# A change to a kernel

A Trainium2 kernel in Tile. Each change is traced through the code before it is run; then its result is given, and at the end why.

## The kernel

This version passes the check below. Parts that the changes do not touch are left out, as marked.

~~~python
import math
from contextlib import ExitStack
import concourse.bass as bass
import concourse.tile as tile
from concourse import mybir
from concourse.bass import ds
from concourse.masks import make_identity
from concourse._compat import with_exitstack
F32 = mybir.dt.float32
BF16 = mybir.dt.bfloat16
I32 = mybir.dt.int32
AF = mybir.ActivationFunctionType
ALU = mybir.AluOpType
AX = mybir.AxisListType
D = 256
H = 8
C = D // H
ED = 64
# ... lines 19 to 32 stand in the diff
    nc = tc.nc
    N = a["x"].shape[0]
    B = a["dst"].shape[0]
    NBLK = N // NB
    assert NBLK * NB == N
    PSUM = bass.MemoryType.PSUM
    dram = ctx.enter_context(tc.tile_pool(name="dram", bufs=1, space=bass.MemoryType.DRAM))
    const = ctx.enter_context(tc.tile_pool(name="const", bufs=1))
    kv_d = dram.tile([N, 2 * D], F32, name="kv_d")
    q_d = dram.tile([N + W, 5 * D // 2], F32, name="q_d")
    rn_d = dram.tile([N, 2 * D], F32, name="rn_d")
    at_d = dram.tile([N, D], F32, name="at_d")
    ident = const.tile([128, 128], F32, name="ident")
    make_identity(nc, ident)
    ident_h = const.tile([128, 128], BF16, name="ident_h")
    nc.vector.tensor_copy(ident_h, ident)
    eps = const.tile([128, 1], F32, name="eps")
    nc.vector.memset(eps, EPS)
    def layernorm(pool, dst, src, n):
        st = pool.tile([NB, n, 6], F32, name="ln_st")
        mv = pool.tile([NB, n, 2], F32, name="ln_mv")
        for j in range(n):
            nc.vector.bn_stats(st[:, j, :], src[:, j, :])
        for j in range(n):
            nc.vector.bn_aggr(mv[:, j, :], st[:, j, :])
        rs = pool.tile([NB, n], F32, name="ln_rs")
        nc.scalar.activation(rs, mv[:, :, 1], AF.Sqrt, bias=eps[:NB])
        nc.vector.reciprocal(rs, rs)
# ... lines 61 to 81 stand in the diff
            n = min(128, B - g * 128)
# ... lines 83 to 100 stand in the diff
            for t in range(T):
                tp = lkp.tile([128, 2, 128], F32, name="tp")
# ... lines 103 to 133 stand in the diff
        nc.vector.memset(ones, 1.0)
# ... lines 135 to 181 stand in the diff
        nc.vector.memset(zq, 0.0)
        nc.sync.dma_start(q_d[N : N + W, :], zq)
        for b in range(NBLK):
            rows = slice(b * NB, (b + 1) * NB)
            xt = p1.tile([NB, 1, D], F32, name="xt")
            nc.sync.dma_start(xt[:, 0, :], a["x"][rows, :])
            rn = p1.tile([NB, 2, D], F32, name="rn")
            layernorm(p1, rn[:, 1:2, :], xt, 1)
            tp = p1_tr.tile([128, 2, NB], F32, name="tp")
            for k in range(2):
                nc.tensor.transpose(tp[:, k, :], rn[:, 1, k * 128 : (k + 1) * 128], ident[:NB, :NB])
            xT = p1.tile([128, 2, NB], F32, name="xT")
            nc.scalar.copy(xT, tp)
            qs = p1_mm.tile([NB, 2 * D], F32, name="qs")
            kv = p1_mm.tile([NB, 2 * D], F32, name="kv")
            for ps, c0 in ((qs, 0), (kv, 2 * D)):
                for k in range(2):
                    nc.tensor.matmul(ps, xT[:, k, :], wp[:, k, c0 : c0 + 2 * D], start=(k == 0), stop=(k == 1))
            qt = p1.tile([NB, 5 * D // 2], F32, name="qt")
            nc.vector.scalar_tensor_tensor(qt[:, 0:D], qs[:, 0:D], scale, bp[:, 0:D], op0=ALU.mult, op1=ALU.add)
            nc.vector.tensor_tensor(rn[:, 0, :], qs[:, D:], bp[:, D : 2 * D], ALU.add)
            kvt = p1.tile([NB, 2 * D], F32, name="kvt")
            nc.vector.tensor_tensor(kvt, kv, bp[:, 2 * D :], ALU.add)
            q3 = qt[:, D:].bitcast(BF16)
            nc.scalar.copy(q3[:, 0:D], qt[:, 0:D])
            qr = p1.tile([NB, D], F32, name="qr")
            nc.gpsimd.tensor_tensor(qr, qt[:, 0:D], q3[:, 0:D], ALU.subtract)
            nc.scalar.copy(q3[:, D : 2 * D], qr)
            nc.gpsimd.tensor_tensor(q3[:, 2 * D :], qr, q3[:, D : 2 * D], ALU.subtract)
            nc.scalar.dma_start(q_d[rows, :], qt)
# ... lines 212 to 224 stand in the diff
        web = fc.tile([128, H // 2, 2 * C], F32, name="web")
        nc.vector.memset(web, 0.0)
        for i in range(2):
            nc.sync.dma_start(web[i * ED : (i + 1) * ED, :, i * C : (i + 1) * C],
                              a["weT"].rearrange("d (j i c) -> i d j c", i=2, c=C)[i])
        K = ED + H + W
        v1 = fc.tile([128, H], F32, name="v1")
        nc.gpsimd.iota(v1, pattern=[[1, H]], base=ED, channel_multiplier=-1, allow_small_or_imprecise_dtypes=True)
        nc.vector.tensor_scalar(v1, v1, 0.0, None, op0=ALU.is_equal)
# ... lines 234 to 253 stand in the diff
                tc.tile_pool(name="f_o", bufs=1, space=PSUM) as f_o, \
                tc.tile_pool(name="f_g", bufs=1, space=PSUM) as f_g:
# ... lines 256 to 354 stand in the diff
                if 0 <= i - 1 < B:
                    soft(i - 1)
                if 0 <= i - 2 < B:
                    gather(i - 2)
        with tc.tile_pool(name="fm", bufs=2) as fm, tc.tile_pool(name="fm_ps", bufs=2, space=PSUM) as fmp:
            for b in range(NBLK):
                A = fm.tile([NB, 2, H * PR], F32, name="A")
                for s in range(2):
                    nc.gpsimd.indirect_dma_start(out=A[:, s, :], out_offset=None, in_=part_d.rearrange("r h w -> r (h w)"),
                                                 in_offset=bass.IndirectOffsetOnAxis(ap=idp[:NB, b, s : s + 1], axis=0))
                A4 = A.rearrange("p s (h w) -> p s h w", w=PR)
                nm = fm.tile([NB, H], F32, name="nm")
                nc.vector.tensor_tensor(nm, A4[:, 0, :, PR - 1], A4[:, 1, :, PR - 1], ALU.min)
                w = fm.tile([NB, 2, H], F32, name="w")
                nc.vector.tensor_tensor(w, nm.rearrange("p (o h) -> p o h", o=1).to_broadcast([NB, 2, H]),
                                        A4[:, :, :, PR - 1], ALU.subtract)
                nc.scalar.activation(w, w, AF.Exp)
                ws = fm.tile([NB, 2, H], F32, name="ws")
                nc.vector.tensor_tensor(ws, w, A4[:, :, :, PR - 2], ALU.mult)
                den = fm.tile([NB, H], F32, name="den")
# ... lines 375 to 403 stand in the diff
        nodes = gen.tile([128, NBLK, 2], F32, name="nodes")
        with tc.tile_pool(name="rng", bufs=1) as rng, tc.tile_pool(name="rng_ps", bufs=1, space=PSUM) as rps:
            G = (B + 127) // 128
            FAR = float(2 * B + 2)
            dmin = rng.tile([128, G], F32, name="dmin")
            dmax = rng.tile([128, G], F32, name="dmax")
            nc.vector.memset(dmin, 1.0e9)
            nc.vector.memset(dmax, -1.0e9)
            for g in range(G):
                n = min(128, B - g * 128)
                dt = rng.tile([128, BE], I32, name="dt", bufs=2)
                nc.sync.dma_start(dt[:n], a["dst"][g * 128 : g * 128 + n, :])
                nc.vector.tensor_reduce(dmin[:n, g : g + 1], dt[:n], AX.X, ALU.min)
                nc.vector.tensor_reduce(dmax[:n, g : g + 1], dt[:n], AX.X, ALU.max)
            nc.gpsimd.iota(nodes[:, :, 0], pattern=[[NB, NBLK]], base=0, channel_multiplier=1,
                           allow_small_or_imprecise_dtypes=True)
            nc.gpsimd.iota(nodes[:, :, 1], pattern=[[NB, NBLK]], base=0, channel_multiplier=0,
                           allow_small_or_imprecise_dtypes=True)
            first = rng.tile([128, NBLK], F32, name="first")
            nc.vector.tensor_copy(first, nodes[:, :, 1])
            last = rng.tile([128, NBLK], F32, name="last")
            nc.vector.tensor_scalar(last, first, float(NB - 1), None, op0=ALU.add)
            num = rng.tile([128, G], F32, name="num")
            nc.gpsimd.iota(num, pattern=[[128, G]], base=0, channel_multiplier=1,
                           allow_small_or_imprecise_dtypes=True)
            num_f = rng.tile([128, G], F32, name="num_f")
            nc.vector.tensor_scalar(num_f, num, FAR, None, op0=ALU.subtract)
            num_1 = rng.tile([128, G], F32, name="num_1")
            nc.vector.tensor_scalar(num_1, num, 1.0, None, op0=ALU.add)
            lo = rng.tile([128, NBLK], F32, name="lo")
            hi = rng.tile([128, NBLK], F32, name="hi")
            nc.vector.memset(lo, FAR)
            nc.vector.memset(hi, 0.0)
            for g in range(G):
                gs = slice(g, g + 1)
                ge = rng.tile([128, NBLK], F32, name="ge", bufs=2)
                nc.vector.tensor_scalar(ge, last, dmin[:, gs], None, op0=ALU.is_ge)
                hit = rng.tile([128, NBLK], F32, name="hit", bufs=2)
# ... lines 442 to 447 left out
            for i, (v, op) in enumerate(((lo, ALU.min), (hi, ALU.max))):
                tp = rps.tile([NBLK, 128], F32, name="tp")
                nc.tensor.transpose(tp, v, ident)
                nc.vector.tensor_reduce(lh[:, i : i + 1], tp, AX.X, op)
            row = rng.tile([1, 2, NBLK], F32, name="row")
            for i in range(2):
                tp = rps.tile([1, NBLK], F32, name="tr")
# ... lines 455 to 459 left out
        with tc.tile_pool(name="p2c", bufs=1) as p2c, tc.tile_pool(name="p2l", bufs=2) as p2l, \
                tc.tile_pool(name="p2", bufs=2) as p2, \
                tc.tile_pool(name="ps_eq", bufs=2, space=PSUM) as ps_eq, \
                tc.tile_pool(name="ps_mx", bufs=2, space=PSUM) as ps_mx, \
                tc.tile_pool(name="ps_1", bufs=1, space=PSUM) as ps_1:
# ... lines 465 to 467 left out
            sf = p2c.tile([2 * H, H], F32, name="sf")
            nc.vector.tensor_tensor(sf, ident[: 2 * H, 0:H], ident[: 2 * H, H : 2 * H], ALU.add)
            nc.vector.tensor_copy(sel, sf.rearrange("p (h o) -> p h o", o=1).to_broadcast([2 * H, H, NB]))
            iota = p2c.tile([128, NB], F32, name="iota")
            nc.gpsimd.iota(iota, pattern=[[1, NB]], base=0, channel_multiplier=0,
                           allow_small_or_imprecise_dtypes=True)
# ... lines 474 to 478 left out
            with tc.For_i(0, NBLK, 1) as b:
# ... lines 480 to 486 left out
                def load(pipe, iv):
                    i = nc.s_assert_within(lo_b + iv, 0, B - 1)
                    sd = pipe.intermediate_tile([128, 2, T], I32, name="sd")
                    ea = pipe.intermediate_tile([128, T, ED], F32, name="ea")
                    dr = pipe.intermediate_tile([NB, BE], I32, name="dr")
                    kv = pipe.intermediate_tile([128, T, 2, D], F32, name="kv")
                    nc.sync.dma_start(sd, a["sd"][ds(i, 1)].rearrange("o p s t -> (o p) s t"))
                    nc.scalar.dma_start(dr, a["dst"][ds(i, 1), :].to_broadcast([NB, BE]))
                    nc.sync.dma_start(ea, a["edge"][ds(i, 1)].rearrange("o p t d -> (o p) t d"))
                    for t in range(T):
                        nc.gpsimd.indirect_dma_start(
                            out=kv[:, t].rearrange("p s d -> p (s d)"), out_offset=None, in_=kv_d,
                            in_offset=bass.IndirectOffsetOnAxis(ap=sd[:, 0, t : t + 1], axis=0))
                    return sd, ea, dr, kv
                def score(pipe, iv, loaded):
                    sd, ea, dr, kv = loaded
                    toN = pipe.intermediate_tile([NB, T, 128], F32, name="toN")
                    nc.vector.tensor_scalar(toN, dr.rearrange("n (e t) -> n t e", t=T), blk[:NB, 0:1], None,
                                            op0=ALU.is_equal)
                    off = pipe.intermediate_tile([NB, T * 128], BF16, name="off")
                    nc.vector.tensor_scalar(off, toN.rearrange("n t e -> n (t e)"), 1.0, -NEG,
                                            op0=ALU.subtract, op1=ALU.mult)
# ... lines 509 to 511 left out
                    nc.vector.tensor_tensor(
                        toE, ids.rearrange("p (o n) -> p o n", o=1).to_broadcast([128, T, NB]),
                        dc.rearrange("p (t o) -> p t o", o=1).to_broadcast([128, T, NB]), ALU.is_equal)
                    aT_ps = ps_1.tile([ED, T, 128], F32, name="aT_ps")
                    for t in range(T):
                        nc.tensor.transpose(aT_ps[:, t, :], ea[:, t, :], ident)
                    aT = p2.tile([ED, T, 128], F32, name="aT")
                    nc.scalar.copy(aT, aT_ps)
                    e_sb = p2.tile([128, T, D], F32, name="e_sb")
                    prod = p2.tile([128, T, D], F32, name="prod")
                    for t in range(T):
                        eq = ps_eq.tile([128, 2, D], F32, name="eq")
                        nc.tensor.matmul(eq[:, 0, :], aT[:, t, :], we, start=True, stop=True)
# ... lines 525 to 537 stand in the diff
                    split = p2.tile([128, T, 2, H], BF16, name="split")
                    nc.vector.tensor_copy(split[:, :, 0, :], al)
                    nc.vector.tensor_tensor(split[:, :, 1, :], al, split[:, :, 0, :], ALU.subtract)
                    alT_ps = ps_1.tile([2 * H, T, 128], BF16, name="alT_ps")
                    for t in range(T):
                        nc.tensor.transpose(alT_ps[:, t, :], split[:, t].rearrange("p s h -> p (s h)"), ident_h)
                    alT = p2.tile([2 * H, T * 128], BF16, name="alT")
                    nc.scalar.copy(alT, alT_ps.rearrange("p t e -> p (t e)"))
                    mn = p2.tile([NB, H], F32, name="mn")
                    for h in range(H):
# ... lines 548 to 550 left out
                        nc.vector.tensor_tensor_reduce(junk, mx, off, 1.0, m[:, h : h + 1], ALU.add, ALU.max,
# ... lines 552 to 554 left out
                    nc.scalar.activation(c, c, AF.Exp)
# ... lines 556 to 560 left out
                    nc.vector.tensor_tensor(sh, al, me, ALU.subtract)
                    wv = p2.tile([128, T * H, C + 1], F32, name="wv")
                    nc.scalar.activation(wv[:, :, C], sh.rearrange("p t h -> p (t h)"), AF.Exp)
                    nc.gpsimd.tensor_tensor(wv[:, :, 0:C], ve.rearrange("p t (h c) -> p (t h) c", c=C),
                                            wv[:, :, C : C + 1].to_broadcast([128, T * H, C]), ALU.mult)
                    ag = ps_1.tile([NB, H * (C + 1)], F32, name="ag")
# ... lines 567 to 569 left out
                    nc.vector.tensor_tensor(acc, acc, c.rearrange("p (h o) -> p h o", o=1)
                                            .to_broadcast([NB, H, C + 1]), ALU.mult)
                    nc.vector.tensor_tensor(acc, acc, ag.rearrange("p (h c) -> p h c", c=C + 1), ALU.add)
# ... lines 573 to 576 left out
                at = p2.tile([NB, H, C], F32, name="at")
# ... lines 578 to 586 left out
    with tc.tile_pool(name="p3c", bufs=1) as p3c, tc.tile_pool(name="p3", bufs=2) as p3, \
            tc.tile_pool(name="p3_tr", bufs=2, space=PSUM) as p3_tr, \
            tc.tile_pool(name="p3_mm", bufs=2, space=PSUM) as p3_mm, \
            tc.tile_pool(name="p3_tk", bufs=2, space=PSUM) as p3_tk, \
            tc.tile_pool(name="p3_ex", bufs=1, space=PSUM) as p3_ex:
# ... lines 592 to 612 left out
        rows_sb = p3c.tile([NB, a["rows"].shape[1]], F32, name="rows_sb")
        nc.sync.dma_start(rows_sb, a["rows"].to_broadcast([NB, a["rows"].shape[1]]))
        row = {n: rows_sb[:, i * D : (i + 1) * D] for i, n in enumerate(ROWS[:-1])}
# ... lines 616 to 626 left out
        for b0 in range(0, NBLK, 2):
            n = min(2, NBLK - b0)
            M = n * NB
# ... lines 630 to 636 left out
            at = p3.tile([NB, n, D], F32, name="at", tag="at")
# ... lines 638 to 661 left out
                tp = p3_tr.tile([128, 2, M], F32, name="tp", tag="tp")
# ... lines 663 to 745 left out
                e1 = p3.tile([128, M], F32, name="e1", tag="e1")
# ... lines 747 to 761 left out
def kernel(**inputs):
# ... lines 763 to 768 left out
    N, E = v["x"].shape[0], v["src"].shape[0]
    B = -(-E // BE)
# ... lines 771 to 774 left out
    edge = np.zeros((B * BE, ED), v["edge_attr_64"].dtype)
# ... lines 776 to 779 left out
    rows = {**gnn, **ffn, "wb1": wb[:D], "wb2": wb[D : 2 * D], "wb3": wb[2 * D :]}
# ... lines 781 to 807 left out
~~~

## The check

Each version is built for the chip and then run in the instruction-level simulator with its race detector on. The run must end, and the outputs must be finite and agree with the reference within bounds. A version can fail by a data race, a semaphore race, a deadlock, NaN or inf, wrong values, a read of memory that it has not written, or a refusal by the build. The simulator fills memory that was never written with NaN and refuses most reads of bytes that still belong to an earlier tile. Tile gives a tile its slot at its first write; tiles of one tag take their slots in the order in which the code first writes them, while other ready work may be reordered; a deadlock over slots is found when the kernel is built.

## Change 1, to the kernel above

~~~diff
--- before.py
+++ after.py
@@ -19,14 +19,15 @@
 FF = 4 * D
 NE = 4
 NB = 125
-T = 3
+T = 4
 BE = 128 * T
 NEG = -1.0e30
 EPS = 1e-5
-W = 16
-GB = 8
+W = 8
+GQ = 4
 XW = 2 * D + ED + H + W
-PR = 2 * C + ED + 2
+PR = C + ED + 2
+KV_COLUMNS = [(0, 0, 512), (512, 512, 128), (768, 640, 64), (640, 704, 128), (832, 832, 192)]
 ROWS = ["ln1_g", "ln1_b", "ln2_g", "ln2_b", "b2", "sb3", "wb1", "wb2", "wb3", "gb"]
 @with_exitstack
 def gnn_moe_layer(ctx: ExitStack, tc: tile.TileContext, a: dict, out: bass.AP):
@@ -61,21 +62,30 @@
         for j in range(n):
             nc.vector.tensor_scalar(dst[:, j, :], src[:, j, :], mv[:, j, 0:1], rs[:, j : j + 1],
                                     op0=ALU.subtract, op1=ALU.mult)
-    NG = (B + GB - 1) // GB
+    NT = B * T
+    NG = (B + GQ - 1) // GQ
     tab = ctx.enter_context(tc.tile_pool(name="tab", bufs=1))
-    srcT = tab.tile([128, T, B], I32, name="srcT")
+    srcT = tab.tile([128, B, T], I32, name="srcT")
     relT = tab.tile([128, B, T], F32, name="relT")
     idq = tab.tile([128, NG], I32, name="idq")
     idp = tab.tile([128, NBLK, 2], I32, name="idp")
     jcol = tab.tile([128, 1], F32, name="jcol")
     flag = tab.tile([1, 1], I32, name="flag")
-    rel_d = dram.tile([B, T * 128], BF16, name="rel_d")
+    rel_d = dram.tile([T, B, 128], BF16, name="rel_d")
     with tc.tile_pool(name="lk", bufs=1) as lk, tc.tile_pool(name="lk2", bufs=2) as lk2, \
             tc.tile_pool(name="lk_ps", bufs=2, space=PSUM) as lkp:
         G = (B + 127) // 128
-        F = lk.tile([128, NG * GB], F32, name="F")
-        L = lk.tile([128, NG * GB], F32, name="L")
-        nc.vector.memset(F, 0.0)
+        S = NT // NBLK
+        SLACK = 24
+        WIN = S + (NT - S * NBLK) + 2 * SLACK
+        PL = SLACK + 1
+        NP = PL + max(NT, S * (NBLK - 1) + WIN) + 1
+        F = lk.tile([128, NP], F32, name="F")
+        L = lk.tile([128, NP], F32, name="L")
+        for v in (F, L):
+            nc.vector.memset(v[:, :PL], -1.0)
+            nc.vector.memset(v[:, PL + NT :], 1.0e6)
+        Ft, Lt = F[:, PL : PL + NT], L[:, PL : PL + NT]
         dm = lk.tile([128, G, 2], F32, name="dm")
         nc.vector.memset(dm, 0.0)
         for g in range(G):
@@ -83,18 +93,17 @@
             gs = slice(g * 128, g * 128 + n)
             sdt = lk2.tile([128, 128, 2, T], I32, name="sdt")
             nc.sync.dma_start(sdt[:n], a["sd"][gs])
-            df = lk2.tile([128, 128, T], F32, name="df")
-            nc.vector.tensor_copy(df[:n], sdt[:n, :, 1, :])
+            df = lk2.tile([128, T, 128], F32, name="df")
+            flat = df.rearrange("b t e -> b (t e)")
+            nc.vector.tensor_copy(df[:n].rearrange("b t (p s) -> b (t p) s", s=T), sdt[:n, :, 1, :])
             sf = lk2.tile([128, T, 128], F32, name="sf")
-            nc.vector.tensor_copy(sf[:n], sdt[:n, :, 0, :].rearrange("b p t -> b t p"))
+            nc.vector.tensor_copy(sf[:n].rearrange("b t (p s) -> b (t p) s", s=T), sdt[:n, :, 0, :])
             rel = lk2.tile([128, T, 128], F32, name="rel")
-            nc.vector.tensor_scalar(rel[:n], df[:n].rearrange("b p t -> b t p"), df[:n, 0, 0:1], None,
-                                    op0=ALU.subtract)
-            relb = lk2.tile([128, T * 128], BF16, name="relb")
-            nc.vector.tensor_copy(relb[:n], rel[:n].rearrange("b t p -> b (t p)"))
-            nc.scalar.dma_start(rel_d[gs, :], relb[:n])
+            nc.vector.tensor_tensor(rel[:n], df[:n], df[:n, :, 0:1].to_broadcast([n, T, 128]), ALU.subtract)
+            relb = lk2.tile([128, T, 128], BF16, name="relb")
+            nc.vector.tensor_copy(relb[:n], rel[:n])
+            nc.scalar.dma_start(rel_d[:, gs, :].rearrange("t b e -> b t e"), relb[:n])
             dd = lk2.tile([128, T * 128 - 1], F32, name="dd")
-            flat = df.rearrange("b p t -> b (p t)")
             nc.vector.tensor_tensor(dd[:n], flat[:n, 1:], flat[:n, : T * 128 - 1], ALU.subtract)
             nc.vector.tensor_reduce(dm[:n, g, 0:1], dd[:n], AX.X, ALU.max)
             nc.vector.tensor_reduce(dm[:n, g, 1:2], dd[:n], AX.X, ALU.min)
@@ -103,31 +112,44 @@
                 nc.tensor.transpose(tp[:, 0, :n], rel[:n, t, :], ident[:n, :n])
                 nc.tensor.transpose(tp[:, 1, :n], sf[:n, t, :], ident[:n, :n])
                 nc.vector.tensor_copy(relT[:, gs, t], tp[:, 0, :n])
-                nc.vector.tensor_copy(srcT[:, t, gs], tp[:, 1, :n])
-            for v, e in ((F, flat[:n, 0:1]), (L, flat[:n, T * 128 - 1 : T * 128])):
-                eb = lk2.tile([128, 128], F32, name="eb")
-                nc.vector.tensor_copy(eb[:n], e.to_broadcast([n, 128]))
-                bc = lkp.tile([128, 128], F32, name="bc")
-                nc.tensor.matmul(bc[:, :n], eb[:n], ident[:n, :n], start=True, stop=True)
-                nc.vector.tensor_copy(v[:, gs], bc[:, :n])
-        bad = lk.tile([128, 8], F32, name="bad")
-        ext = lk.tile([128, 8], F32, name="ext")
-        d1 = lk.tile([128, B], F32, name="d1")
-        nc.vector.tensor_reduce(ext[:, 0:1], dm[:, :, 0], AX.X, ALU.max)
-        nc.vector.tensor_reduce(ext[:, 1:2], dm[:, :, 1], AX.X, ALU.min)
-        nc.vector.tensor_tensor(d1, L[:, :B], F[:, :B], ALU.subtract)
-        nc.vector.tensor_reduce(ext[:, 2:3], d1, AX.X, ALU.max)
-        nc.vector.tensor_tensor(d1[:, 1:], F[:, 1:B], L[:, : B - 1], ALU.subtract)
-        nc.vector.tensor_reduce(ext[:, 3:4], d1[:, 1:], AX.X, ALU.max)
-        nc.vector.tensor_reduce(ext[:, 4:5], d1[:, 1:], AX.X, ALU.min)
-        nc.vector.tensor_tensor(d1[:, 2:], F[:, 2:B], L[:, : B - 2], ALU.subtract)
-        nc.vector.tensor_reduce(ext[:, 5:6], d1[:, 2:], AX.X, ALU.min)
-        nc.vector.tensor_copy(ext[:, 6:7], F[:, 0:1])
-        nc.vector.tensor_copy(ext[:, 7:8], L[:, B - 1 : B])
-        for i, (op, v) in enumerate(((ALU.is_gt, 1.0), (ALU.is_lt, 0.0), (ALU.is_gt, W - 1.0), (ALU.is_gt, 1.0),
-                                     (ALU.is_lt, 0.0), (ALU.is_lt, 1.0), (ALU.not_equal, 0.0),
-                                     (ALU.is_lt, N - 1.0))):
-            nc.vector.tensor_scalar(bad[:, i : i + 1], ext[:, i : i + 1], v, None, op0=op)
+                nc.vector.tensor_copy(srcT[:, gs, t], tp[:, 1, :n])
+            for v, e in ((Ft, 0), (Lt, 127)):
+                for t in range(T):
+                    eb = lk2.tile([128, 128], F32, name="eb")
+                    nc.vector.tensor_copy(eb[:n], df[:n, t, e : e + 1].to_broadcast([n, 128]))
+                    bc = lkp.tile([128, 128], F32, name="bc")
+                    nc.tensor.matmul(bc[:, :n], eb[:n], ident[:n, :n], start=True, stop=True)
+                    nc.vector.tensor_copy(v.rearrange("p (b t) -> p b t", t=T)[:, gs, t], bc[:, :n])
+        def seen(v, off):
+            return bass.AP(v.tensor, v[:, off : off + 1].offset, [v.ap[0], (S, NBLK), (1, 1)])
+        d1 = lk.tile([128, NT], F32, name="d1")
+        nid = lk.tile([128, NBLK], F32, name="nid")
+        nc.gpsimd.iota(nid, pattern=[[NB, NBLK]], base=0, channel_multiplier=1, allow_small_or_imprecise_dtypes=True)
+        n0 = lk.tile([128, NBLK], F32, name="n0")
+        nc.gpsimd.iota(n0, pattern=[[NB, NBLK]], base=0, channel_multiplier=0, allow_small_or_imprecise_dtypes=True)
+        e1 = lk.tile([128, NBLK, 1], F32, name="e1")
+        nb3 = n0.rearrange("p (b o) -> p b o", o=1)
+        checks = (
+            (None, dm[:, :, 0], None, ALU.max, ALU.is_gt, 1.0),
+            (None, dm[:, :, 1], None, ALU.min, ALU.is_lt, 0.0),
+            (d1, Lt, Ft, ALU.max, ALU.is_gt, W - 1.0),
+            (d1[:, 1:], Ft[:, 1:], Lt[:, : NT - 1], ALU.max, ALU.is_gt, 1.0),
+            (d1[:, 1:], Ft[:, 1:], Lt[:, : NT - 1], ALU.min, ALU.is_lt, 0.0),
+            (d1[:, 2:], Ft[:, 2:], Lt[:, : NT - 2], ALU.min, ALU.is_lt, 1.0),
+            (None, Ft[:, 0:1], None, ALU.max, ALU.is_gt, 0.0),
+            (None, Ft[:, 0:1], None, ALU.min, ALU.is_lt, 0.0),
+            (None, Lt[:, NT - 1 :], None, ALU.min, ALU.is_lt, N - 1.0),
+            (e1, seen(L, 0), nb3, ALU.max, ALU.is_gt, -1.0),
+            (e1, seen(F, WIN + 1), nb3, ALU.min, ALU.is_lt, float(NB)),
+        )
+        bad = lk.tile([128, len(checks)], F32, name="bad")
+        ext = lk.tile([128, len(checks)], F32, name="ext")
+        for i, (d, u, v, red, op, lim) in enumerate(checks):
+            if v is not None:
+                nc.vector.tensor_tensor(d, u, v, ALU.subtract)
+                u = d
+            nc.vector.tensor_reduce(ext[:, i : i + 1], u, AX.XY if len(u.shape) > 2 else AX.X, red)
+            nc.vector.tensor_scalar(bad[:, i : i + 1], ext[:, i : i + 1], lim, None, op0=op)
         nbad = lk.tile([128, 1], F32, name="nbad")
         nc.vector.tensor_reduce(nbad, bad, AX.X, ALU.add)
         ones = lk.tile([128, 1], F32, name="ones")
@@ -135,47 +157,61 @@
         tot = lkp.tile([1, 1], F32, name="tot", bufs=1)
         nc.tensor.matmul(tot, nbad, ones, start=True, stop=True)
         nc.vector.tensor_scalar(flag, tot, 0.5, None, op0=ALU.is_lt)
-        pb = lk.tile([128, GB], F32, name="pb")
-        nc.gpsimd.iota(pb, pattern=[[-W, GB]], base=0, channel_multiplier=1, allow_small_or_imprecise_dtypes=True)
-        own = lk.tile([128, GB], F32, name="own")
+        pb = lk.tile([128, GQ * T], F32, name="pb")
+        nc.gpsimd.iota(pb, pattern=[[-W, GQ * T]], base=0, channel_multiplier=1, allow_small_or_imprecise_dtypes=True)
+        own = lk.tile([128, GQ * T], F32, name="own")
         nc.vector.tensor_scalar(own, pb, 0.0, None, op0=ALU.is_ge)
         nc.vector.scalar_tensor_tensor(own, pb, float(W), own, op0=ALU.is_lt, op1=ALU.mult)
         nc.vector.tensor_tensor(pb, pb, own, ALU.mult)
         nc.vector.tensor_reduce(jcol, pb, AX.X, ALU.add)
-        fo = lk.tile([128, NG, GB], F32, name="fo")
-        nc.vector.tensor_tensor(fo, F.rearrange("p (g b) -> p g b", b=GB),
-                                own.rearrange("p (o b) -> p o b", o=1).to_broadcast([128, NG, GB]), ALU.mult)
+        fp = lk.tile([128, NG * GQ * T], F32, name="fp")
+        nc.vector.memset(fp[:, NT:], 0.0)
+        nc.vector.tensor_copy(fp[:, :NT], Ft)
+        for q in range(GQ):
+            nc.vector.tensor_tensor(
+                fp.rearrange("p (g q t) -> p g q t", q=GQ, t=T)[:, :, q, :],
+                fp.rearrange("p (g q t) -> p g q t", q=GQ, t=T)[:, :, q, :],
+                own.rearrange("p (o t q) -> p o t q", o=1, q=GQ)[:, :, :, q].to_broadcast([128, NG, T]), ALU.mult)
         fq = lk.tile([128, NG], F32, name="fq")
-        nc.vector.tensor_reduce(fq, fo, AX.X, ALU.add)
+        nc.vector.tensor_reduce(fq, fp.rearrange("p (g s) -> p g s", s=GQ * T), AX.X, ALU.add)
         nc.vector.tensor_scalar(idq, fq, jcol[:, 0:1], None, op0=ALU.add)
-        step = lk.tile([128, B], F32, name="step")
-        nc.vector.tensor_tensor(step[:, 1:], F[:, : B - 1], F[:, 1:B], ALU.subtract)
-        nc.vector.tensor_scalar(step[:, 1:], step[:, 1:], float(W), None, op0=ALU.add)
-        nid = lk.tile([128, NBLK], F32, name="nid")
-        nc.gpsimd.iota(nid, pattern=[[NB, NBLK]], base=0, channel_multiplier=1, allow_small_or_imprecise_dtypes=True)
+        step = lk.tile([128, NP], F32, name="step")
+        cum = lk.tile([128, NP], F32, name="cum")
+        nc.vector.memset(step, 0.0)
+        nc.vector.memset(cum, 0.0)
+        nc.vector.tensor_tensor(step[:, PL + 1 : PL + NT], Ft[:, : NT - 1], Ft[:, 1:], ALU.subtract)
+        nc.vector.tensor_scalar(step[:, PL + 1 : PL + NT], step[:, PL + 1 : PL + NT], float(W), None, op0=ALU.add)
+        nc.gpsimd.iota(cum[:, PL : PL + NT], pattern=[[W, NT]], base=0, channel_multiplier=0,
+                       allow_small_or_imprecise_dtypes=True)
+        nc.vector.tensor_tensor(cum[:, PL : PL + NT], cum[:, PL : PL + NT], Ft, ALU.subtract)
+        def near(v, off):
+            return bass.AP(v.tensor, v[:, off : off + 1].offset, [v.ap[0], (S, NBLK), (1, WIN - 1)])
         rw = lk.tile([128, NBLK, 2], F32, name="rw")
-        for b in range(NBLK):
-            for i, (v, op) in enumerate(((L[:, : B - 1], ALU.is_lt), (F[:, 1:B], ALU.is_le))):
-                hit = lk2.tile([128, B - 1], F32, name="hit")
-                nc.vector.scalar_tensor_tensor(hit, v, nid[:, b : b + 1], step[:, 1:], op0=op, op1=ALU.mult)
-                nc.vector.tensor_reduce(rw[:, b, i : i + 1], hit, AX.X, ALU.add)
-        for i in range(2):
+        hit = lk.tile([128, NBLK, WIN - 1], F32, name="hit")
+        for i, (v, op) in enumerate(((near(L, 1), ALU.is_lt), (near(F, 2), ALU.is_le))):
+            nc.vector.tensor_tensor(hit, v, nid.rearrange("p (b o) -> p b o", o=1).to_broadcast([128, NBLK, WIN - 1]), op)
+            nc.vector.tensor_tensor(hit, hit, near(step, 2), ALU.mult)
+            nc.vector.tensor_reduce(rw[:, :, i], hit, AX.X, ALU.add)
             nc.vector.tensor_tensor(rw[:, :, i], rw[:, :, i], nid, ALU.add)
+            nc.vector.tensor_tensor(rw[:, :, i : i + 1], rw[:, :, i : i + 1], seen(cum, 1), ALU.add)
         one = lk.tile([128, NBLK], F32, name="one")
         nc.vector.tensor_tensor(one, rw[:, :, 0], rw[:, :, 1], ALU.is_equal)
         far = lk.tile([128, NBLK], F32, name="far")
-        nc.vector.tensor_scalar(far, rw[:, :, 1], -1.0, float(B * W), op0=ALU.mult, op1=ALU.add)
+        nc.vector.tensor_scalar(far, rw[:, :, 1], -1.0, float(NT * W), op0=ALU.mult, op1=ALU.add)
         nc.vector.tensor_tensor(far, far, one, ALU.mult)
         nc.vector.tensor_tensor(rw[:, :, 1], rw[:, :, 1], far, ALU.add)
-        nc.vector.tensor_scalar(idp, rw, 0.0, float(B * W), op0=ALU.max, op1=ALU.min)
+        nc.vector.tensor_scalar(idp, rw, 0.0, float(NT * W), op0=ALU.max, op1=ALU.min)
     is_sorted = nc.values_load(flag[0:1, 0:1], min_val=0, max_val=1)
     with tc.tile_pool(name="p1c", bufs=1) as p1c, tc.tile_pool(name="p1", bufs=3) as p1, \
             tc.tile_pool(name="p1_tr", bufs=2, space=PSUM) as p1_tr, \
             tc.tile_pool(name="p1_mm", bufs=2, space=PSUM) as p1_mm:
         wp = p1c.tile([128, 2, 4 * D], F32, name="wp")
-        nc.sync.dma_start(wp, a["wproj"].rearrange("(k p) n -> p k n", p=128))
+        wsrc = a["wproj"].rearrange("(k p) n -> p k n", p=128)
         bp = p1c.tile([NB, 4 * D], F32, name="bp")
-        nc.scalar.dma_start(bp, a["bproj"].to_broadcast([NB, 4 * D]))
+        bsrc = a["bproj"].to_broadcast([NB, 4 * D])
+        for c0, c1, n in KV_COLUMNS:
+            nc.sync.dma_start(wp[:, :, c1 : c1 + n], wsrc[:, :, c0 : c0 + n])
+            nc.scalar.dma_start(bp[:, c1 : c1 + n], bsrc[:, c0 : c0 + n])
         scale = 1.0 / math.sqrt(C)
         nc.vector.tensor_scalar(bp[:, 0:D], bp[:, 0:D], scale, None, op0=ALU.mult)
         zq = p1c.tile([W, 5 * D // 2], F32, name="zq")
@@ -212,13 +248,13 @@
             nc.sync.dma_start(rn_d[rows, :], rn.rearrange("p t d -> p (t d)"))
             nc.scalar.dma_start(kv_d[rows, :], kvt)
     def sorted_edges(ctx):
-        part_d = dram.tile([B * W + 1, H, PR], F32, name="part_d")
+        part_d = dram.tile([NT * W + 1, H, PR], F32, name="part_d")
         fc = ctx.enter_context(tc.tile_pool(name="fc", bufs=1))
         none = fc.tile([1, H, PR], F32, name="none")
         nc.vector.memset(none, 0.0)
         nc.vector.memset(none[:, :, PR - 1 : PR], -NEG)
-        nc.sync.dma_start(part_d[B * W : B * W + 1].rearrange("o h w -> o (h w)"), none.rearrange("o h w -> o (h w)"))
-        wez = fc.tile([128, H, ED], F32, name="wez")
+        nc.sync.dma_start(part_d[NT * W : NT * W + 1].rearrange("o h w -> o (h w)"), none.rearrange("o h w -> o (h w)"))
+        wez = fc.tile([128, H // 2, 2 * ED], F32, name="wez")
         nc.vector.memset(wez, 0.0)
         wst = fc.tile([ED, D], F32, name="wst")
         nc.sync.dma_start(wst, a["weT"])
@@ -234,20 +270,32 @@
         v2 = fc.tile([128, W], F32, name="v2")
         nc.gpsimd.iota(v2, pattern=[[1, W]], base=ED + H, channel_multiplier=-1, allow_small_or_imprecise_dtypes=True)
         nc.vector.tensor_scalar(v2, v2, 0.0, NEG, op0=ALU.is_equal, op1=ALU.mult)
-        i16 = fc.tile([128, W], F32, name="i16")
-        nc.gpsimd.iota(i16, pattern=[[1, W]], base=0, channel_multiplier=0, allow_small_or_imprecise_dtypes=True)
-        WS = [fc.tile([K, GB, H, W], F32, name=f"ws{i}") for i in range(2)]
+        iw = fc.tile([128, W], F32, name="iw")
+        nc.gpsimd.iota(iw, pattern=[[1, W]], base=0, channel_multiplier=0, allow_small_or_imprecise_dtypes=True)
+        WS = [fc.tile([K, T, GQ, H, W], F32, name=f"ws{i}") for i in range(2)]
         for ws in WS:
-            for b in range(GB):
-                nc.vector.tensor_tensor(ws[ED:K, b], v1[ED:K].rearrange("p (h o) -> p h o", o=1).to_broadcast([K - ED, H, W]),
+            for b in range(T * GQ):
+                nc.vector.tensor_tensor(ws[ED:K, b // GQ, b % GQ],
+                                        v1[ED:K].rearrange("p (h o) -> p h o", o=1).to_broadcast([K - ED, H, W]),
                                         v2[ED:K].rearrange("p (o w) -> p o w", o=1).to_broadcast([K - ED, H, W]), ALU.add)
+        hm = fc.tile([128, 4], F32, name="hm")
+        hv = fc.tile([128, 4, 4], F32, name="hv")
+        nc.gpsimd.iota(hv, pattern=[[-32, 4], [-W, 4]], base=0, channel_multiplier=1, allow_small_or_imprecise_dtypes=True)
+        hw = fc.tile([128, 4, 4], F32, name="hw")
+        nc.vector.tensor_scalar(hw, hv, 0.0, None, op0=ALU.is_ge)
+        nc.vector.tensor_scalar(hv, hv, float(W), None, op0=ALU.is_lt)
+        nc.vector.tensor_tensor(hw, hw, hv, ALU.mult)
+        nc.vector.tensor_reduce(hm, hw.rearrange("p g h -> p h g"), AX.X, ALU.add)
+        hmc = fc.tile([128, 4, C], F32, name="hmc")
+        nc.vector.tensor_copy(hmc, hm.rearrange("p (h o) -> p h o", o=1).to_broadcast([128, 4, C]))
         with tc.tile_pool(name="fw_ps", bufs=1, space=PSUM) as fwp:
             for k in range(2):
                 tp = fwp.tile([128, ED], F32, name="tp")
                 nc.tensor.transpose(tp, wst[:, k * 128 : (k + 1) * 128], ident[:ED, :ED])
                 for h in range(4):
-                    nc.vector.tensor_copy(wez[h * C : (h + 1) * C, 4 * k + h, :], tp[h * C : (h + 1) * C, :])
-        with tc.tile_pool(name="fg", bufs=2) as fg, tc.tile_pool(name="fx", bufs=6) as fx, \
+                    nc.vector.tensor_copy(wez[h * C : (h + 1) * C, 2 * k + h // 2, (h % 2) * ED : (h % 2 + 1) * ED],
+                                          tp[h * C : (h + 1) * C, :])
+        with tc.tile_pool(name="fg", bufs=2) as fg, tc.tile_pool(name="fx", bufs=5) as fx, \
                 tc.tile_pool(name="fw", bufs=3) as fw, \
                 tc.tile_pool(name="f_q", bufs=2, space=PSUM) as f_q, \
                 tc.tile_pool(name="f_m", bufs=4, space=PSUM) as f_m, \
@@ -256,99 +304,116 @@
             groups = {}
             state = {}
             def group(g):
-                n = min(GB, B - g * GB)
+                n = min(GQ, B - g * GQ)
                 qq = fg.tile([128, 5 * D // 2], F32, name="qq")
                 nc.gpsimd.indirect_dma_start(out=qq, out_offset=None, in_=q_d,
                                              in_offset=bass.IndirectOffsetOnAxis(ap=idq[:, g : g + 1], axis=0))
                 q3 = qq[:, D:].bitcast(BF16)
-                qw = fg.tile([3 * W, GB, D], BF16, name="qw")
-                for s in range(3):
-                    for b in range(GB):
-                        nc.sync.dma_start(qw[s * W : (s + 1) * W, b, :], q3[b * W : (b + 1) * W, s * D : (s + 1) * D])
-                rb = fg.tile([3 * W, GB * T * 128], BF16, name="rb")
-                nc.sync.dma_start(rb[:, : n * T * 128], rel_d[g * GB : g * GB + n, :].rearrange("(o b) e -> o (b e)", o=1)
-                                  .to_broadcast([3 * W, n * T * 128]))
-                oh = fg.tile([3 * W, GB * T * 128], BF16, name="oh")
-                nc.vector.tensor_scalar(oh[:, : n * T * 128], rb[:, : n * T * 128], jcol[: 3 * W], None, op0=ALU.is_equal)
+                qw = fg.tile([128, GQ, D], BF16, name="qw")
+                for t in range(T):
+                    for s in range(3):
+                        for q in range(n):
+                            nc.sync.dma_start(qw[32 * t + s * W : 32 * t + (s + 1) * W, q, :],
+                                              q3[32 * t + q * W : 32 * t + (q + 1) * W, s * D : (s + 1) * D])
+                rb = fg.tile([128, GQ, 128], BF16, name="rb")
+                for t in range(T):
+                    nc.sync.dma_start(rb[32 * t : 32 * (t + 1), :n, :].rearrange("p q e -> p (q e)"),
+                                      rel_d[t, g * GQ : g * GQ + n, :].rearrange("(o q) e -> o (q e)", o=1)
+                                      .to_broadcast([32, n * 128]))
+                oh = fg.tile([128, GQ, 128], BF16, name="oh")
+                nc.vector.tensor_scalar(oh[:, :n], rb[:, :n], jcol, None, op0=ALU.is_equal)
                 tp = f_g.tile([128, 512], F32, name="gp", tag="gp")
                 for k in range(2):
                     nc.tensor.transpose(tp[:, k * 128 : (k + 1) * 128], qq[:, k * 128 : (k + 1) * 128], ident)
                 qT = fg.tile([128, 2, 128], F32, name="qT")
                 nc.scalar.copy(qT.rearrange("p k n -> p (k n)"), tp[:, 0:256])
                 ws = WS[g % 2]
-                for k in range(2):
-                    ps = f_g.tile([128, 512], F32, name="gp", tag="gp")
-                    for h in range(4):
-                        nc.tensor.matmul(ps[:ED, h * 128 : (h + 1) * 128], wez[:, 4 * k + h, :], qT[:, k, :],
-                                         start=True, stop=True)
-                    for h in range(4):
-                        nc.scalar.copy(ws[:ED, :, 4 * k + h, :],
-                                       ps[:ED, h * 128 : (h + 1) * 128].rearrange("d (b w) -> d b w", w=W))
+                ps = f_g.tile([128, 512], F32, name="gp", tag="gp")
+                for j in range(H // 2):
+                    nc.tensor.matmul(ps[:, j * 128 : (j + 1) * 128], wez[:, j, :], qT[:, j // 2, :], start=True, stop=True)
+                for j in range(H // 2):
+                    for i in range(2):
+                        nc.scalar.copy(ws[:ED, :, :, 2 * j + i, :].rearrange("d t q w -> d (t q) w"),
+                                       ps[i * ED : (i + 1) * ED, j * 128 : (j + 1) * 128].rearrange("d (b w) -> d b w", w=W))
                 groups[g] = (qw, oh, ws)
             def load(i):
-                X = fx.tile([128, T * XW + 2 * C + 128], F32, name="X")
-                X3 = X[:, : T * XW].rearrange("p (t w) -> p t w", w=XW)
+                X = fx.tile([128, T * XW], F32, name="X")
+                X3 = X.rearrange("p (t w) -> p t w", w=XW)
                 for t in range(T):
-                    nc.gpsimd.indirect_dma_start(out=X[:, t * XW : t * XW + 2 * D], out_offset=None, in_=kv_d,
-                                                 in_offset=bass.IndirectOffsetOnAxis(ap=srcT[:, t, i : i + 1], axis=0))
-                nc.sync.dma_start(X3[:, :, 2 * D : 2 * D + ED], a["edge"][i])
+                    nc.gpsimd.indirect_dma_start(out=X3[:, t, : 2 * D], out_offset=None, in_=kv_d,
+                                                 in_offset=bass.IndirectOffsetOnAxis(ap=srcT[:, i, t : t + 1], axis=0))
+                nc.sync.dma_start(X3[:, :, 2 * D : 2 * D + ED],
+                                  a["edge"][i].rearrange("(t p) s d -> (p s) t d", t=T))
                 state[i] = X, X3
             def score(i):
                 X, X3 = state[i]
-                qw, oh, ws = groups[i // GB]
-                b = i % GB
+                qw, oh, ws = groups[i // GQ]
+                q = i % GQ
                 nc.vector.tensor_tensor(
                     X3[:, :, XW - W :], relT[:, i, :].rearrange("p (t o) -> p t o", o=1).to_broadcast([128, T, W]),
-                    i16.rearrange("p (o w) -> p o w", o=1).to_broadcast([128, T, W]), ALU.not_equal)
+                    iw.rearrange("p (o w) -> p o w", o=1).to_broadcast([128, T, W]), ALU.not_equal)
                 prod = fw.tile([128, T, D], F32, name="prod")
-                for t0 in range(0, T, 2):
-                    n = min(2, T - t0)
-                    qg = f_q.tile([128, 2, D], F32, name="qg")
-                    for t in range(n):
-                        c = (b * T + t0 + t) * 128
-                        nc.tensor.matmul(qg[:, t, :], oh[:, c : c + 128], qw[:, b, :], start=True, stop=True)
-                    nc.vector.tensor_tensor(prod[:, t0 : t0 + n, :], qg[:, :n, :], X3[:, t0 : t0 + n, 0:D], ALU.mult)
+                qgs = [f_q.tile([128, 2, D], F32, name="qg") for _ in range(T // 2)]
+                for t in range(T):
+                    rows = slice(32 * t, 32 * t + 3 * W)
+                    nc.tensor.matmul(qgs[t // 2][:, t % 2, :], oh[rows, q, :], qw[rows, q, :], start=True, stop=True)
+                for u in range(T // 2):
+                    k = X3[:, 2 * u : 2 * u + 2, 0 : 2 * D - D // 2].rearrange("p t (s c) -> p t s c", s=2)[:, :, :, 0 : D // 2]
+                    nc.vector.tensor_tensor(prod[:, 2 * u : 2 * u + 2, :].rearrange("p t (s c) -> p t s c", s=2),
+                                            qgs[u].rearrange("p t (s c) -> p t s c", s=2), k, ALU.mult)
                 nc.vector.tensor_reduce(X3[:, :, 2 * D + ED : 2 * D + ED + H],
                                         prod.rearrange("p t (h c) -> p t h c", c=C), AX.X, ALU.add)
             def soft(i):
                 X, X3 = state[i]
-                qw, oh, ws = groups[i // GB]
-                b = i % GB
+                qw, oh, ws = groups[i // GQ]
+                q = i % GQ
                 xp = f_m.tile([128, T, 128], F32, name="m", tag="m")
                 for t in range(T):
                     nc.tensor.transpose(xp[:K, t, :], X3[:, t, 2 * D :], ident)
-                xT = fw.tile([K, T * 128], F32, name="xT")
-                nc.scalar.copy(xT, xp[:K].rearrange("p t e -> p (t e)"))
-                sp = f_m.tile([128, T * 128], F32, name="m", tag="m")
-                nc.tensor.matmul(sp, ws[:, b].rearrange("k h w -> k (h w)"), xT, start=True, stop=True)
-                os = fw.tile([128, PR], F32, name="os")
-                nc.vector.tensor_reduce(os[:, PR - 1 : PR], sp, AX.X, ALU.max, negate=True)
-                P = fw.tile([128, T * 128], F32, name="P")
-                nc.scalar.activation(P, sp, AF.Exp, bias=os[:, PR - 1 : PR], accum_out=os[:, PR - 2 : PR - 1])
+                xT = fw.tile([K, T, 128], F32, name="xT")
+                nc.scalar.copy(xT, xp[:K])
+                sp = f_m.tile([128, T // 2, 128], F32, name="m", tag="m")
+                for t in range(T):
+                    nc.tensor.matmul(sp[(t % 2) * 64 : (t % 2 + 1) * 64, t // 2, :], ws[:, t, q].rearrange("k h w -> k (h w)"),
+                                     xT[:, t, :], start=True, stop=True)
+                os = fw.tile([128, T // 2, PR], F32, name="os")
+                nc.vector.tensor_reduce(os[:, :, PR - 1], sp, AX.X, ALU.max, negate=True)
+                P = fw.tile([128, T // 2, 128], F32, name="P")
+                for u in range(T // 2):
+                    nc.scalar.activation(P[:, u, :], sp[:, u, :], AF.Exp, bias=os[:, u, PR - 1 : PR],
+                                         accum_out=os[:, u, PR - 2 : PR - 1])
                 state[i] = X, X3, os, P
             def gather(i):
                 X, X3, os, P = state[i]
-                pp = f_m.tile([128, T, 128], F32, name="m", tag="m")
+                pp = f_m.tile([128, T // 2, 128], F32, name="m", tag="m")
+                for u in range(T // 2):
+                    nc.tensor.transpose(pp[:, u, :], P[:, u, :], ident)
+                pT = fw.tile([128, T // 2, 128], F32, name="pT")
+                nc.scalar.copy(pT, pp)
+                op = f_o.tile([128, T // 2, 4 * C + ED], F32, name="o")
+                for u in range(T // 2):
+                    for r in range(4):
+                        t, half = 2 * u + r // 2, r % 2
+                        c0, cs = ((2, 3), (6, 1))[half]
+                        v = X3[:, t, c0 * 64 : c0 * 64 + 64]
+                        va = bass.AP(v.tensor, v.offset, [v.ap[0], (cs * 64, 3), (1, 64)])
+                        nc.tensor.matmul(op[32 * r : 32 * (r + 1), u, :].rearrange("p (s c) -> p s c", s=3),
+                                         pT[:, u, 32 * r : 32 * (r + 1)], va, start=True, stop=True)
+                ov = fw.tile([128, T // 2, 4, C], F32, name="ov")
+                nc.vector.tensor_tensor(ov, op[:, :, : 4 * C].rearrange("p u (h c) -> p u h c", c=C),
+                                        hmc.rearrange("p (o h) c -> p o h c", o=1).to_broadcast([128, T // 2, 4, C]), ALU.mult)
+                nc.vector.tensor_reduce(os[:, :, 0:C], ov.rearrange("p u h c -> p u c h"), AX.X, ALU.add)
+                nc.scalar.copy(os[:, :, C : C + ED], op[:, :, 4 * C :])
                 for t in range(T):
-                    nc.tensor.transpose(pp[:, t, :], P[:, t * 128 : (t + 1) * 128], ident)
-                pT = fw.tile([128, T, 128], F32, name="pT")
-                nc.scalar.copy(pT, pp)
-                op = f_o.tile([128, 2 * C + ED], F32, name="o")
-                for t in range(T):
-                    for j in range(H // 2):
-                        v = X[:, t * XW + D + j * 2 * C : t * XW + D + (j + 1) * 2 * C]
-                        va = bass.AP(v.tensor, v.offset, [v.ap[0], (D - j * 2 * C, 2), (1, 2 * C)])
-                        nc.tensor.matmul(op[j * 2 * W : (j + 1) * 2 * W, :].rearrange("p (s c) -> p s c", s=2),
-                                         pT[:, t, j * 2 * W : (j + 1) * 2 * W], va,
-                                         start=(t == 0), stop=(t == T - 1))
-                nc.vector.tensor_copy(os[:, : 2 * C + ED], op)
-                nc.sync.dma_start(part_d[i * W : (i + 1) * W].rearrange("n h w -> h n w"), os)
+                    r0 = (i * T + t) * W
+                    nc.sync.dma_start(part_d[r0 : r0 + W].rearrange("n h w -> h n w"),
+                                      os[(t % 2) * 64 : (t % 2 + 1) * 64, t // 2, :])
                 del state[i]
-            AHEAD = 4
+            AHEAD = 3
             for i in range(-AHEAD, B + 2):
                 if i + AHEAD < B:
-                    if (i + AHEAD) % GB == 0:
-                        group((i + AHEAD) // GB)
+                    if (i + AHEAD) % GQ == 0:
+                        group((i + AHEAD) // GQ)
                     load(i + AHEAD)
                 if 0 <= i < B:
                     score(i)
@@ -375,29 +440,25 @@
                 nc.vector.scalar_tensor_tensor(den, ws[:, 0], 1e-16, ws[:, 1], op0=ALU.add, op1=ALU.add)
                 nc.vector.reciprocal(den, den)
                 nc.vector.tensor_tensor(w, w, den.rearrange("p (o h) -> p o h", o=1).to_broadcast([NB, 2, H]), ALU.mult)
-                ov = fm.tile([NB, 2, D], F32, name="ov")
-                oa = fm.tile([NB, 2, H * ED], F32, name="oa")
+                ov = fm.tile([NB, 2, H, C], F32, name="ov")
+                oa = fm.tile([NB, 2, H, ED], F32, name="oa")
                 for s in range(2):
-                    v = A[:, s, :]
-                    vv = bass.AP(v.tensor, v.offset, [v.ap[0], (2 * PR, H // 2), (PR + C, 2), (1, C)])
-                    nc.vector.tensor_tensor(ov[:, s].rearrange("p (j i c) -> p j i c", i=2, c=C), vv,
-                                            w[:, s].rearrange("p (j i o) -> p j i o", i=2, o=1)
-                                            .to_broadcast([NB, H // 2, 2, C]), ALU.mult)
-                    nc.vector.tensor_tensor(oa[:, s].rearrange("p (h d) -> p h d", d=ED), A4[:, s, :, 2 * C : 2 * C + ED],
-                                            w[:, s].rearrange("p (h o) -> p h o", o=1).to_broadcast([NB, H, ED]), ALU.mult)
+                    for v, c0, n in ((ov, 0, C), (oa, C, ED)):
+                        nc.vector.tensor_tensor(v[:, s], A4[:, s, :, c0 : c0 + n], w[:, s].rearrange("p (h o) -> p h o", o=1)
+                                                .to_broadcast([NB, H, n]), ALU.mult)
                 nc.gpsimd.tensor_tensor(oa[:, 0], oa[:, 0], oa[:, 1], ALU.add)
                 nc.gpsimd.tensor_tensor(ov[:, 0], ov[:, 0], ov[:, 1], ALU.add)
                 tp = fmp.tile([128, H // 2, NB], F32, name="tp")
                 for j in range(H // 2):
-                    nc.tensor.transpose(tp[:, j, :], oa[:, 0, j * 128 : (j + 1) * 128], ident[:NB, :NB])
+                    nc.tensor.transpose(tp[:, j, :], oa[:, 0, 2 * j : 2 * j + 2].rearrange("p h d -> p (h d)"), ident[:NB, :NB])
                 oT = fm.tile([128, H // 2, NB], F32, name="oT")
                 nc.scalar.copy(oT, tp)
                 ps = fmp.tile([NB, D], F32, name="ps")
                 for j in range(H // 2):
                     nc.tensor.matmul(ps[:, j * 2 * C : (j + 1) * 2 * C], oT[:, j, :], web[:, j, :], start=True, stop=True)
-                at = fm.tile([NB, D], F32, name="at")
-                nc.vector.tensor_tensor(at, ps, ov[:, 0], ALU.add)
-                nc.sync.dma_start(at_d[b * NB : (b + 1) * NB, :], at)
+                at = fm.tile([NB, H, C], F32, name="at")
+                nc.vector.tensor_tensor(at, ps.rearrange("p (h c) -> p h c", c=C), ov[:, 0], ALU.add)
+                nc.sync.dma_start(at_d[b * NB : (b + 1) * NB, :], at.rearrange("p h c -> p (h c)"))
     def any_edges(ctx):
         gen = ctx.enter_context(tc.tile_pool(name="gen", bufs=1))
         bounds = gen.tile([1, 2, NBLK], I32, name="bounds")
@@ -525,13 +586,19 @@
                         nc.tensor.matmul(eq[:, 1, :], toN[:, t, :], qb, start=True, stop=True)
                         nc.scalar.copy(e_sb[:, t, :], eq[:, 0, :])
                         ke = p2.tile([128, D], F32, name="ke")
-                        nc.vector.tensor_tensor(ke, kv[:, t, 0, :], e_sb[:, t, :], ALU.add)
+                        kt = kv[:, t].rearrange("p s d -> p (s d)")[:, 0 : 3 * D // 2]
+                        nc.vector.tensor_tensor(ke.rearrange("p (s c) -> p s c", s=2),
+                                                kt.rearrange("p (s c) -> p s c", s=2)[:, :, 0 : D // 2],
+                                                e_sb[:, t, :].rearrange("p (s c) -> p s c", s=2), ALU.add)
                         nc.vector.tensor_tensor(prod[:, t, :], eq[:, 1, :], ke, ALU.mult)
                     al = pipe.intermediate_tile([128, T, H], F32, name="al")
                     nc.vector.tensor_reduce(al.rearrange("p t h -> p (t h)"),
                                             prod.rearrange("p t (h c) -> p (t h) c", c=C), AX.X, ALU.add)
                     ve = pipe.intermediate_tile([128, T, D], F32, name="ve")
-                    nc.gpsimd.tensor_tensor(ve, kv[:, :, 1, :], e_sb, ALU.add)
+                    kvf = kv.rearrange("p t s d -> p t (s d)")
+                    for i, v0, n in ((2, 0, 64), (5, 64, 64), (6, 128, 128)):
+                        nc.gpsimd.tensor_tensor(ve[:, :, v0 : v0 + n], kvf[:, :, i * 64 : i * 64 + n],
+                                                e_sb[:, :, v0 : v0 + n], ALU.add)
                     return toN, off, toE, al, ve
                 def attend(pipe, iv, scored):
                     toN, off, toE, al, ve = scored
~~~

### Trace

1. The hunks, in order.
- Constants: T 4, BE 512, W 8, GQ 4, XW 592, PR 98, K = 64+8+8 = 80, `KV_COLUMNS`.
- Tables: `srcT` [128,B,T], `rel_d` [T,B,128], padded `F`, `L` of width NP.
- `df`, `sf`, `rel` in (t, p s) order.
- Per-tile `Ft`, `Lt`, the strided view `seen`, eleven checks.
- `fp`, `idq`, `step`, `cum`, `near`, `idp`.
- `wp`, `bp` loaded with permuted columns.
- `part_d` NT*W+1 rows, `wez` [128,4,128].
- `WS` [80,4,4,8,8], `hm`, `hmc`, `fx` bufs 5.
- `group`, `load`, `score`, `soft`, `gather`: new shapes in `f_m`, `f_o`; AHEAD 3.
- Merge loop with PR 98.
- `any_edges` reads permuted `kv`.

2. Does the column permutation agree with its readers? Destinations are 0..512, 512..640, 640..704, 704..832 and 832..1024, so `wp` and `bp` are covered. Relative to `kv`, this gives k[0:128] at 0, v[0:64] at 128, k[128:256] at 192 and v[64:256] at 320. `score` splits 0..384 in two and reads at 0 and 192, both k. In `gather`, half 0 has c0 2, cs 3: columns 128, 320, 512, that is v[0:64], v[64:128], edge. Half 1 has c0 6, cs 1: columns 384, 448, 512, that is v[128:192], v[192:256], edge. `any_edges` reads 128, 320 and 384..512 into `ve` 0, 64, 128. All readers match.

3. Are the table views written and in bounds? `F` and `L` get `[:PL]` and `[PL+NT:]` by memset, and the middle by the `bc` copies over all g and t. `seen(F, WIN + 1)` ends at WIN+1+S*(NBLK-1); NP-1 is at least PL+S*(NBLK-1)+WIN with PL 25. `near(F, 2)` ends at WIN+S*(NBLK-1). Both lie inside. `step` and `cum` are memset whole. `d1` is written whole by the third check before the sliced uses. `memset(fp[:, NT:], 0.0)` has width (NG*4-B)*4, which is zero when B is a multiple of 4. The value of B is not printed, so this stays open as a possible refusal.

4. Does `idq` match `qw`? `own[p, j]` is 1 for j = p//8, and `jcol` is p mod 8. `own` is read as (t q), so j = 4t+q and partitions 32t+8q..+8 hold window (q, t). `qw[32t+8s.., q]` is loaded from `q3[32t+8q..]`. For t=3, s=2, q=3 the destination is 112..120 and the source 120..128. Rows 32t+24..32t+32 of `qw` are never written, and `rows = slice(32 * t, 32 * t + 3 * W)` stops at 32t+24. Columns q ≥ n are read only for i ≥ B, which never runs. `rb[:, :n]` is written on all 128 partitions before `oh`. No unwritten byte is read here.

5. PSUM space: `qg` [128,2,256] f32 is 2048 B, 2 banks for two bufs. Tag `m` is sized by `xp` [128,4,128], 2048 B, 4 banks. `o` is 2*192*4 = 1536 B, 1 bank. `gp` takes 1 bank. The total is 8 of 8. In `any_edges`, `aT_ps` grows to 2048 B and `alT_ps` to 1024 B, one bank each; the `ps_mx` tile line is left out. SBUF growth in `fx` is small: 5 × 9472 B.

6. Slots. `load(i+3)` takes the `X` slot of tile i-2. That slot is freed by the `gather(i-2)` matmuls, which need `pT` and the single `o` slot freed by `gather(i-3)`. None of these waits on the load's gpsimd or sync DMAs of this trip. `group(g)` runs at i = 4g-3. It reuses the `fg` slot last read by `score(4g-5)` and the `WS` buffer last read by `soft(4g-5)` at i = 4g-4, both already traced. `score` holds two `qg` tiles in a pool of two bufs. No cycle forms.

7. The `score` matmuls, by hand. The line is `nc.tensor.matmul(qgs[t // 2][:, t % 2, :], oh[rows, q, :], qw[rows, q, :], start=True, stop=True)`.
- t=0: operands on partitions 0..24, output `qgs[0]` bytes 0..1024, partitions 0..128.
- t=1: operands on 32..56, output `qgs[0]` bytes 1024..2048, the same bank and all four quadrants.
- t=2: operands on 64..88, into `qgs[1]`, first half.
- t=3: operands on 96..120, into `qgs[1]`, second half.

The Trainium skill, "TensorE: Matmul & The Clock Gate", takes the row tile from the operands' start partition, allows 0, 32, 64 and 96, and says that matmuls in distinct row groups run concurrently. So the operands are legal, and t=0 and t=1 are row tiles (0,0) and (32,0), issued back to back.

8. Does anything keep t=0 and t=1 apart? The Trainium skill, "PSUM — Partial Sum Buffer", says that different row tiles cannot access one bank at the same time, that software must synchronise them, and that the collision was measured at four or more fp32 columns. These outputs have 256 columns. In-order completion does not help, because the writes overlap in time. Tile gives two TensorE instructions queue order only, with no wait. No other instruction stands between the four matmuls: the VectorE `tensor_tensor` readers follow in a separate `for u` loop. The old code had every matmul on partitions 0..48, one row tile, so sharing the bank was harmless. Now two row tiles write one bank with nothing between them, first in `score(0)`, and again for t=2 and t=3. This is a bank conflict.

9. Do `soft` and `gather` repeat it? In `soft`, `ws[:, t, q]` is [80,64] and `xT[:, t, :]` starts at partition 0; outputs start at partitions 0 and 64, which are column tiles on disjoint partitions. In `gather`, K is 128 and outputs start at 32r, again column tiles. Each matmul is its own group with `start=True`, which clears bits and not data. `hm[p,h]` is 1 for (p mod 32)//8 = h, which picks the row's head. `os` is filled at 0..32, 32..96, 96 and 97 before the store, and 64 partitions (h w) match `"n h w -> h n w"`. These close.

10. `group`: `wez[:, j, :]` holds heads 2j and 2j+1 with `qT[:, j // 2, :]`, and the zero rows come from the memset. The ScalarE copy moves `ps[64:128]` to `ws[:64]`, a quadrant-aligned shift with a single input; the Trainium skill does not say more on it. In `load`, edge (t, p, s) lands on partition 4p+s of tile t, the same order as `df`. The merge reads 0..32 and 32..96 of each 98-wide row, as stored.

11. Is `score` reached? The branch on `is_sorted` is left out, and the data is not printed. The flag needs, among other things, sorted `dst`, a last node at most 7 above the first per 128 edges, and both window checks. If the flag is 0, only `any_edges` runs, and step 2 found it consistent.

12. Weighing. A refusal would come first, but the only candidate is the empty memset, which depends on an unprinted B. The conflict of steps 7 and 8 follows from printed lines and occurs in every `score` call once the sorted path runs. No wrong value, unwritten read or deadlock was found before it. The forecast is a data race: a PSUM bank conflict between row tiles in `qgs[0]`.

Verdict before the run: it fails with a data race (chance of passing: 22 in 100).

### Result

The version failed with a data race.

~~~text
PsumBankConflict: PSUM bank conflict (core 0): PE WRITE(qg_2528) and the earlier PE WRITE(qg_2528) both use PSUM bank 0, partitions 0-31, and nothing orders them: the earlier instruction is PE instruction #381 and engine PE is only synchronized with PE instructions through #375. PSUM collision: two Tensor Engine matmuls from different row tiles (stationary operands at SBUF partitions 0 and 32, tiling mode 32x128) write the same PSUM bank quadrant (partitions 0-127 and 0-127) without ordering. The PE array runs different row tiles of one tiling mode concurrently; on trn2 this is NRT error 1004 (PSUM_COLLISION) at 4 or more fp32 columns per matmul and silently wrong sums at 1-2 columns.
Prior Instruction I-2530 :  PE Matmult wait:S[DMAHW2_49]>=480 out=[dt.float32@qg_2528_set:[[512, 128], [1, 256]]] in=[dt.bfloat16@qw_2396_set:[[1024, 24], [1, 256]], dt.bfloat16@oh_2450_set:[[512, 24], [1, 128]]] start_tensor_calc=True stop_tensor_calc=True tile_size=(32, 128) tile_position=(0, 0) ldweights=False  update:S[PE_49]++1
Current Instruction I-2531 :  PE Matmult wait:S[DMAHW2_49]>=496 out=[dt.float32@qg_2528_set+256:[[512, 128], [1, 256]]] in=[dt.bfloat16@qw_2396_set+32768:[[1024, 24], [1, 256]], dt.bfloat16@oh_2450_set+16384:[[512, 24], [1, 128]]] start_tensor_calc=True stop_tensor_calc=True tile_size=(32, 128) tile_position=(32, 0) ldweights=False  update:S[PE_49]++1
~~~

## Trying a fix

Steps 7 and 8 found this fault. The message's I-2530 and I-2531 are t=0 and t=1 in qg_2528: stationary operands at partitions 0 and 32, one bank, quadrants 0-127. With all eight banks taken, the repair must order the reuse of two qg banks through their VectorE readers.

~~~diff
--- before.py
+++ after.py
@@ -354,12 +354,11 @@
                     iw.rearrange("p (o w) -> p o w", o=1).to_broadcast([128, T, W]), ALU.not_equal)
                 prod = fw.tile([128, T, D], F32, name="prod")
-                qgs = [f_q.tile([128, 2, D], F32, name="qg") for _ in range(T // 2)]
                 for t in range(T):
                     rows = slice(32 * t, 32 * t + 3 * W)
-                    nc.tensor.matmul(qgs[t // 2][:, t % 2, :], oh[rows, q, :], qw[rows, q, :], start=True, stop=True)
-                for u in range(T // 2):
-                    k = X3[:, 2 * u : 2 * u + 2, 0 : 2 * D - D // 2].rearrange("p t (s c) -> p t s c", s=2)[:, :, :, 0 : D // 2]
-                    nc.vector.tensor_tensor(prod[:, 2 * u : 2 * u + 2, :].rearrange("p t (s c) -> p t s c", s=2),
-                                            qgs[u].rearrange("p t (s c) -> p t s c", s=2), k, ALU.mult)
+                    qg = f_q.tile([128, D], F32, name="qg")
+                    nc.tensor.matmul(qg, oh[rows, q, :], qw[rows, q, :], start=True, stop=True)
+                    k = X3[:, t, 0 : 2 * D - D // 2].rearrange("p (s c) -> p s c", s=2)[:, :, 0 : D // 2]
+                    nc.vector.tensor_tensor(prod[:, t, :].rearrange("p (s c) -> p s c", s=2),
+                                            qg.rearrange("p (s c) -> p s c", s=2), k, ALU.mult)
                 nc.vector.tensor_reduce(X3[:, :, 2 * D + ED : 2 * D + ED + H],
                                         prod.rearrange("p t (h c) -> p t h c", c=C), AX.X, ALU.add)
~~~

Each row tile now writes its own qg tile, padded to a bank. With two buffers, t=2 waits for the multiply that read t=0, and t=3 for that of t=1; the next score call waits likewise. The total stays at eight banks. The k view still reads columns 0 and 192. Each wait points to earlier work, so no slot cycle forms. The main risk is a later fault that the conflict hid, such as wrong values in the merge. Chance of passing: 82 in 100.

The patched version passed the check.

The pass confirms the cause and the order through the VectorE multiplies; the patched version was not run on a chip. The patch cures the fault. It gives up the two-tile multiply and makes t=2 and t=3 wait for multiplies of the same call. "must order the reuse" is too strong: storing the operands of each bank's two tiles at one partition start in `qw` and `oh` would also do.

## Why change 1 failed

The rule that decides is the one that step 8 takes from the PSUM page: different row tiles must not write one bank at once, and software has to order them. Before the change the `qg` matmuls shared a bank too, but all read partitions 0..48, one row tile.

A chip would be harmed: that page reports error 1004 at four or more fp32 columns, and these matmuls write 256.

The trace in hindsight. Steps 7 and 8 decided it. Step 5 is false in "SBUF growth in `fx` is small: 5 × 9472 B": that product, 47360 B, is the new total, and the old one was 6 × 7968 = 47808 B, so the pool shrank by 448 B. Step 11 rested on the left-out branch and unprinted data; the message shows the sorted path ran. Step 3's doubt over `memset(fp[:, NT:], 0.0)` rested on the unprinted B; the build accepted it. The trace named no second fault, the run of the patched version showed none, and that version keeps the lines of steps 9 and 10.

To carry over. When a change moves matmul operands to different 32-partition starts, list the start partition and the PSUM tile of each matmul. Two different starts in one tiling mode that write one bank on the same quadrants, with nothing ordering the two matmuls, collide even at disjoint columns.
